# A change to a kernel

A Trainium2 kernel in raw Bass. Each change is traced through the code before it is run; then its result is given, and at the end why.

## The inputs

From the reference program:

~~~python
kernel_name = 'mk_decoder_preln_d1_seqx_r8_20c5a9'
~~~

The reference program's inputs, by name, type and shape:

~~~text
x: float32 [8, 128, 128]
ctx_1024: float32 [8, 128, 128]
L0_attn_Wq: float32 [128, 128]
L0_attn_Wk: float32 [128, 128]
L0_attn_Wv: float32 [128, 128]
L0_attn_Wo: float32 [128, 128]
L0_attn_log_c: float32 []
L0_attn_log_beta: float32 []
L0_xattn_igate_kernel: float32 [384, 4]
L0_xattn_igate_bias: float32 [4]
L0_xattn_fgate_kernel: float32 [384, 4]
L0_xattn_fgate_bias: float32 [4]
L0_xattn_outnorm_scale: float32 [128]
L0_ffn_router_w: float32 [8, 128]
L0_ffn_gate_w: float32 [8, 128, 256]
L0_ffn_gate_b: float32 [8, 256]
L0_ffn_up_w: float32 [8, 128, 256]
L0_ffn_up_b: float32 [8, 256]
L0_ffn_down_w: float32 [8, 256, 128]
L0_ffn_down_b: float32 [8, 128]
~~~

## The kernel

This version passes the check below. Parts that the changes do not touch are left out, as marked.

~~~python
import numpy as np
import concourse.bass as bass
from concourse import mybir
from contextlib import ExitStack
B, S, D = 8, 128, 128
NT = B * S
H, DH = 16, 8
XH, XD = 4, 32
E, F, FC = 8, 256, 2
CB = 4
NCH = B // CB
CT = CB * S
PB = 2
NP = B // PB
PT_ = PB * S
ACT_AT = {(13, 1): [("front", 0, 0)], (14, 2): [("front", 0, 2)], (14, 6): [("front", 0, 3)], (15, 7): [("rows", 0)],
          (17, 2): [("rows", 1)], (17, 3): [("front", 0, 4)], (17, 5): [("rows", 2), ("rows", 3), ("outs", 0)],
          (18, 6): [("outs", 1), ("outs", 2)], (19, 7): [("outs", 3)],
          (20, 2): [("back", 0, 0), ("front", 1, 0), ("front", 1, 2)],
          (20, 6): [("front", 1, 3), ("back", 0, 1), ("back", 0, 2), ("rows", 4), ("rows", 5), ("back", 0, 6), ("outs", 4), ("rows", 6)],
          (21, 1): [("outs", 5), ("back", 0, 7), ("front", 1, 4), ("rows", 7), ("outs", 6)],
          (22, 1): [("back", 0, 8)], (22, 2): [("outs", 7)], (28, 1): [("back", 1, 6)], (29, 1): [("back", 1, 7)],
          (30, 1): [("back", 1, 8)]}
DVE_AT = {(9, 5): [("stat", 0)], (10, 7): [("stat", 1)], (12, 4): [("stat", 2)], (13, 3): [("stat", 3)],
          (13, 7): [("front", 0, 1)], (14, 7): [("front", 0, 3)],
          (15, 3): [("front", 0, 4), ("front", 0, 5), ("front", 0, 6)], (16, 1): [("stat", 4)],
          (16, 5): [("front", 0, 7)], (16, 6): [("stat", 5)], (17, 1): [("rows", 0)], (17, 3): [("rows", 1)],
          (18, 7): [("rows", 2), ("rows", 3)], (20, 1): [("back", 0, 0), ("stat", 6)],
          (20, 5): [("stat", 7), ("front", 1, 1)],
          (20, 6): [("front", 1, 2), ("back", 0, 1), ("front", 1, 3), ("back", 0, 2), ("front", 1, 4), ("front", 1, 5), ("back", 0, 3), ("front", 1, 6), ("front", 1, 7), ("back", 0, 5), ("rows", 4), ("rows", 5)],
          (20, 7): [("back", 0, 6), ("rows", 6)], (21, 1): [("back", 0, 7), ("rows", 7)], (22, 1): [("back", 0, 9)],
          (24, 1): [("back", 1, 0)], (25, 2): [("back", 1, 1)], (26, 1): [("back", 1, 4)], (27, 2): [("back", 1, 5)],
          (28, 2): [("back", 1, 6)], (29, 1): [("back", 1, 7)], (36, 2): [("back", 1, 9)]}
PE_AT = {(13, 5): [("front", 0, 1)], (14, 1): [("front", 0, 2)],
         (14, 6): [("front", 0, 3), ("front", 0, 4), ("front", 0, 5)], (15, 2): [("ex", 0)], (16, 1): [("qk", 0)],
         (16, 6): [("ex", 1), ("qk", 1), ("ex", 2), ("ex", 3)], (17, 2): [("outs", 0)], (17, 4): [("qk", 2)],
         (18, 1): [("qk", 3), ("outs", 1)], (18, 5): [("outs", 2)], (19, 5): [("outs", 3)],
         (20, 2): [("front", 1, 1), ("front", 1, 2), ("front", 1, 3), ("front", 1, 4), ("front", 1, 5), ("ex", 4), ("qk", 4), ("back", 0, 5)],
         (20, 3): [("ex", 5), ("qk", 5), ("outs", 4)],
         (21, 1): [("ex", 6), ("back", 0, 6), ("qk", 6), ("outs", 5), ("ex", 7), ("qk", 7), ("outs", 6)],
         (22, 1): [("back", 0, 8), ("outs", 7), ("back", 0, 9)], (28, 1): [("back", 1, 5)],
         (29, 1): [("back", 1, 6)], (30, 1): [("back", 1, 8)], (34, 2): [("back", 1, 9)]}
POOL_BLOCKS = 2
POOL_CENTRE = 16
WAIT_BIAS = 13
WARM = (3, 6, 2, 9, 1, 5)
HALF = S // 2
NU = 2 * B
M0 = NU + 6
WS = 3
LOWS = 2 * NCH
UW = 768
SLOTS = 8
LN_EPS, ATT_EPS, HEAD_EPS = 1e-5, 1e-8, 1e-6
FAR = 1e30
C_ID = 0
C_BLK = 128
C_CM = 256
C_NSEL = 320
C_COL = C_NSEL
(K_ONE, K_C, K_G1, K_G2, K_M3, K_M36, K_EPS, K_SEPS, K_R8, K_HALF, K_1, K_HEPS, K_EPSB) = range(13)
C_IOTA = C_COL + 16
C_MEAN = C_IOTA + CB * E
C_TOT = C_MEAN + XH
B_ID = 0
B_SEL = 128
B_SEL2 = B_SEL + 8
B_MASK = B_SEL2 + 2 * S
B_SLOT = B_MASK + S
B_HEAD = B_SLOT + 2
B_NSEL = B_HEAD + XH
B_TOT = B_NSEL + CB
LN_SHIFT = float(np.exp(2 * (0.693 - 0.25)))
def constants():
    c = np.zeros((128, C_TOT), np.float32)
    p = np.arange(128)
    d = p // 4 % DH
    same = lambda f: f[:, None] == f[None, :]
    c[:, C_ID:C_ID + 128] = np.eye(128)
    c[:, C_BLK:C_BLK + 128] = same(p // 32) & same(p % 4)
    c[:, C_CM:C_CM + HALF] = np.where(np.arange(HALF)[None, :] > (p % HALF)[:, None], FAR, 0.0)
    col = c[:, C_COL:C_COL + 16]
    col[:, K_ONE] = d < 3
    col[:, K_C] = (d >= 3) & (d < 6)
    col[:, K_G1] = -1.0 * ((d < 6) & (d % 3 >= 1))
    col[:, K_G2] = -1.0 * ((d < 6) & (d % 3 == 2))
    col[:, K_M3] = d < 3
    col[:, K_M36] = (d >= 3) & (d < 6)
    col[:, K_EPS] = LN_EPS
    col[:, K_SEPS] = LN_SHIFT * ATT_EPS
    col[:, K_R8] = 8 ** -0.5
    col[:, K_HALF] = 0.5
    col[:, K_1] = 1.0
    col[:, K_HEPS] = HEAD_EPS
    for h in range(XH):
        c[:, C_MEAN + h] = -1.0 / XD * (p // XD == h)
    c[:, C_IOTA:C_MEAN] = np.tile(np.arange(E), CB)[None, :]
    b = np.zeros((128, B_TOT), np.float32)
    b[:, B_ID:B_ID + 128] = np.eye(128)
    for part in range(3):
        b[8 * part:8 * part + 8, B_SEL:B_SEL + 8] = np.eye(8)
        for i in range(2):
            for j in range(2):
                at = B_SEL2 + i * S + j * HALF
                b[8 * part + 4 * i + 2 + j, at:at + HALF] = 1.0
    b[:, B_MASK:B_MASK + S] = np.where(p[:, None] > p[None, :], -FAR, 0.0)
    b[:, B_SLOT] = d < 6
    b[:, B_SLOT + 1] = d < 3
    for h in range(XH):
        b[:, B_HEAD + h] = p % XH == h
    for n in range(CB):
        b[:, B_NSEL + n] = -1.0 * ((p % 32 < CB * XH) & (p % 32 // XH == n))
    tri = np.triu(np.ones((S, S), np.float32))
    return c, b.astype(mybir.dt.np(mybir.dt.bfloat16)), tri
def head_rows():
    p = np.arange(128)
    return (8 * (p // 32 % 2) + 2 * (p % 4) + p // 64) * DH + p // 4 % DH
def stack_rows():
    r = np.zeros((128, 4, PT_), np.float32)
    row = np.arange(128)
    r[(row // DH % SLOTS == 6) & (row % DH >= 3) & (row % DH < 6)] = 1.0
    return r.astype(mybir.dt.np(mybir.dt.bfloat16))
def decoder_layer(nc, x, ctx, ctx_t, wq_t, wk_t, wv_t, wo_t, log_c, log_beta, gates_k, gates_b,
                  norm_scale, router_t, gate_w, gate_b, up_w, up_b, down_w, down_b,
                  const_f, const_b, const_t, stack_init, no_rows, out):
    fp32, bf16, fp32r = mybir.dt.float32, mybir.dt.bfloat16, mybir.dt.float32r
    u8, u32 = mybir.dt.uint8, mybir.dt.uint32
    ALU, ACT, AX = mybir.AluOpType, mybir.ActivationFunctionType, mybir.AxisListType
    es = ExitStack()
    with es:
        def sb(name, shape, dt=fp32):
            return es.enter_context(nc.sbuf_tensor(name, shape, dt))
        def over(old, shape, dt=fp32, at=0):
            n = int(np.prod(shape[1:]))
            axes = " ".join("abcd"[:len(shape) - 1])
            flat = old[0:shape[0], at:at + n]
            flat = flat if dt == fp32 else flat.bitcast(dt)
            return flat.rearrange(f"p ({axes}) -> p {axes}", **dict(zip("abcd", shape[1:])))
        def sem(name):
            return es.enter_context(nc.semaphore(name))
        q_dram = nc.dram_tensor("q_split", [NP, 4, SLOTS, DH, 4, PT_], bf16, kind="Internal").ap()
        k_dram = nc.dram_tensor("k_split", [NP, SLOTS, 2, 2, DH, 4, PT_], bf16, kind="Internal").ap()
        n_dram = nc.dram_tensor("n_split", [NP, 2, 2, DH, 4, PT_], bf16, kind="Internal").ap()
        cf = sb("cf", [128, C_TOT])
        cb = sb("cb", [128, B_TOT], bf16)
        ident = cf[:, C_ID:C_ID + 128]
        ident_b = cb[:, B_ID:B_ID + 128]
        headblk = cf[:, C_BLK:C_BLK + 128]
        col = lambda k, p=slice(0, 128): cf[p, C_COL + k:C_COL + k + 1]
        x_sb = sb("x_sb", [128, B, D])
        x1 = x_sb
        x2 = x_sb
        wq_sb, wk_sb, wv_sb, wo_sb = (sb(n, [128, 128]) for n in ("wq_sb", "wk_sb", "wv_sb", "wo_sb"))
        par = sb("par", [128, 2])
        par_w = sb("par_w", [128, 4, 2])
        coef = sb("coef", [128, 1])
        eps_col = sb("eps_col", [128, 1])
        nbeta = sb("nbeta", [128, 1])
        ctx_sb = sb("ctx_sb", [128, B, D])
        acc = ctx_sb
        ctx1 = sb("ctx1", [128, B, XH, XD + 1])
        vmean = sb("vmean", [128, NCH, CB, XH])
        wg_raw = sb("wg_raw", [128, 3, 2 * XH])
        wg = sb("wg", [128, 3 * XH])
        gb = sb("gb", [128, 2 * XH])
        tri = sb("tri", [128, S])
        scale_row = sb("scale_row", [128, D])
        rw = sb("rw", [128, E])
        wgu = sb("wgu", [128, E, 2, F])
        gub = sb("gub", [128, 2, E * FC])
        db = sb("db", [E, D])
        bst = sb("bst", [128, 2, CB, 6])
        mv = sb("mv", [128, 2, CB, 2])
        rs = sb("rs", [128, 2, 5, CB])
        xn = sb("xn", [128, CB, D])
        xT = sb("xT", [128, NT])
        proj_mem = sb("proj_mem", [128, 8 * CT])
        qkf = over(proj_mem, [128, 2, CT])
        qk_sq = over(proj_mem, [128, 2, CT], at=2 * CT)
        wn = over(proj_mem, [128, 2, CT], at=4 * CT)
        r1 = over(proj_mem, [128, 2, CT], at=6 * CT)
        w1_mem = sb("w1_mem", [128, 2 * CT])
# ... lines 183 to 247 left out
        P1 = es.enter_context(nc.psum_tensor("P1", [128, 2, 512], fp32))
        P2 = es.enter_context(nc.psum_tensor("P2", [128, 2, 512], fp32))
        P3 = es.enter_context(nc.psum_tensor("P3", [128, 2, 512], fp32))
        PO = es.enter_context(nc.psum_tensor("PO", [128, 512], fp32))
        PM = es.enter_context(nc.psum_tensor("PM", [128, 512], fp32))
        names = ("cf_in par_in cb_in wqkv_in misc_in ctx_in exp_in stack0 out_done qsplit_done "
                 "q0_stored k0_stored n0_stored hn_done mv0_done mv1_done mv2_done r0_done xn_done tr_full xT_done v_full nrm_full qkf_done "
                 "sq_done v_done wn_done split_b split_c split_done low_done centred vmean_done gc_full coef_done init_done chain_a "
                 "chain_d chain_p d2_full n1_full e2_done l1_done sqn_done wt_done lp_done ds_done pT_done "
                 "shift_done oT_done ge_done da_done sel_done prod_done dist_done nm_done o_copied o_done "
                 "x1_done gt_done causal_done nmT_full t_full pv_done oT_full wo_full g_full pre_done l1p_done "
# ... lines 259 to 269 left out
            def __init__(self, i, k):
                self.i, self.k = i, k
            def __add__(self, d):
                return At(self.i, self.k + d)
            def __sub__(self, d):
                return At(self.i, self.k - d)
            def there(self):
                return self.i is not None or 0 <= self.k < NU
            def n(self, more=0):
                v = self.k + more
                if self.i is None:
                    return v if v > 0 else None
                assert v > 0, "a wait on a register stays above zero"
                return self.i * 4 + v
            def batch(self, more=0):
                v = 2 * (self.k // 4) + (self.k % 2) + more
                if self.i is None:
                    return v
                assert v > 0, "a wait on a register stays above zero"
                return self.i * 2 + v
            def ends_batch(self):
                return self.k % 4 >= 2 and self.there()
        def wait(eng, name, n):
            if n is None or (isinstance(n, int) and n <= 0):
                return
            eng.wait_ge(sm[name], n)
        def pass_waits(eng):
            eng.sem_inc(sm["passed"], 1)
        def steps(step, first, last):
            for s in range(first, last + 1):
                step(At(None, s))
        def linker(eng, name):
            count = [0]
            def link(ins):
                count[0] += 1
                ins.then_inc(sm[name], 1)
                eng.wait_ge(sm[name], count[0])
            return link
        NO = {(k, c): 2 * k + c for k in range(3) for c in range(NCH)}
        HG = (((0, 3), (3, 4)), ((0, 4),))
        MV = ("mv0_done", "mv1_done", "mv2_done")
        def chunk(t, c):
            return t[:, c * CB:(c + 1) * CB]
        def tok(t, c, b=None):
            return t[:, c * CT:(c + 1) * CT] if b is None else t[:, c * CT + b * S:c * CT + (b + 1) * S]
        def wide(t, *shape):
            return t.broadcast_to(list(shape))
# ... lines 317 to 333 left out
        def joint_bank(t):
            return PO[:, 384:512] if t.k == NU - 1 else PM[:, 0:128]
        def front_banks(c):
            return (P1[:, 0, :], P1[:, 1, :]) if c == 0 else (P3[:, 0, :], P3[:, 1, :])
        def rows_bank(c):
            return PM[:, :] if c == 0 else P3[:, 0, :]
        def exp_bank(m):
            return P1[:, m % 2, :] if m < CB else P3[:, 0, :]
        def qk_bank(m):
            return P2[:, 0, :] if m < CB else PM[:, :]
        def cross_bank(m):
            return P2[:, 1, :] if m < CB else P3[:, 1, :]
        def back_banks(c):
            return (P1[:, 0, :], P1[:, 1, :]) if c == 0 else (P3[:, 0, :], P3[:, 1, :])
        def router_banks(c):
            return (PO[:, :], PO[:, :]) if c == 0 else (P3[:, 0, :], P3[:, 1, :])
        def y_bank(z, b):
            if z < 2 * E - 1:
                return PO[:, b * D:(b + 1) * D]
            return (PM[:, 0:D], P3[:, 0, 0:D], P3[:, 1, 0:D], PO[:, 0:D])[b]
        @block.sync
        def _(sp):
# ... lines 356 to 377 left out
            def store_q(n, done):
                sp.wait_ge(sm["qsplit_done"], n // 2 + 1)
                sp.wait_ge(sm["low_done"], n // 2 * 2 + 2)
                cols = slice(n % 2 * PT_, (n % 2 + 1) * PT_)
                for jk in range(4):
                    rows = slice(jk * 32, (jk + 1) * 32)
                    sp.dma_start(q_dram[n, jk].rearrange("s d g t -> (d g) s t"),
                                 split[n // 2][rows, 0, :, cols]).then_inc(done, 16)
            def store_kn(n, k_done, n_done):
                sp.wait_ge(sm["split_done"], n // 2 + 1)
                cols = slice(n % 2 * PT_, (n % 2 + 1) * PT_)
                sp.dma_start(k_dram[n].rearrange("s j k d g t -> (j k d g) s t"),
                             split[n // 2][:, 1, :, cols]).then_inc(k_done, 16)
                sp.dma_start(n_dram[n].rearrange("j k d g t -> (j k d g) t"), nsl[:, n // 2, cols]).then_inc(n_done, 16)
            def next_stack(bp, k):
                sp.wait_ge(sm["d2_full"], bp * 4 + (2 * k - 2))
                sp.wait_ge(sm["n1_full"], bp * 4 + (2 * k - 2))
                load_stack(sp, bp, k)
# ... lines 396 to 474 left out
            def blocks(c):
                pool.wait_ge(sm["xblk_zero"], 16 * (c + 1))
                pool.wait_ge(sm["xT_done"], NO[1, c] + 1)
                for h in range(XH):
                    r = slice(h * XD, (h + 1) * XD)
                    link(pool.tensor_copy(xblk[c][r, :, h, :], tok(xT, c)[r, :].rearrange("p (b s) -> p b s", b=CB)))
                pool.sem_inc(sm["blk_done"], 1)
            def centre(c):
                pool.wait_ge(sm["ctx_in"], 32)
                pool.wait_ge(sm["vmean_done"], c + 1)
                pool.tensor_tensor(chunk(ctx1, c)[:, :, :, 0:XD], chunk(ctx_sb, c).rearrange("p b (h d) -> p b h d", h=XH),
                                   vmean[:, c, :, :].unsqueeze(3).broadcast_to([128, CB, XH, XD]), ALU.add).then_inc(sm["centred"], 1)
# ... lines 487 to 493 left out
            def prepare(z):
                w = wgu[:, z % E, :, :].rearrange("p g f -> p (g f)")
                hi = whi[z % WS][:, :, :].rearrange("p g f -> p (g f)")
                lo = wlo[z % WS][:, :, :].rearrange("p g f -> p (g f)")
                if z >= WS:
                    pool.wait_ge(sm["gu_full"], 2 * (z - WS) + 2)
                pool.tensor_copy(hi, w).then_inc(sm["whi_done"], 1)
                pool.wait_ge(sm["whi_done"], z + 1)
                pass_waits(pool)
                pool.tensor_tensor(lo, w, hi, ALU.subtract).then_inc(sm["w_ready"], 1)
            def add(z):
                pool.wait_ge(sm["y_done"], z + 1)
                if z == 0:
                    pool.wait_ge(sm["acc_done"], 1)
                wait(pool, "added", z)
                pool.tensor_tensor(chunk(acc, 0), chunk(acc, 0), yw[:, :, :], ALU.add).then_inc(sm["added"], 1)
# ... lines 510 to 518 left out
        def _(act):
            link = linker(act, "chain_a")
            A = act.activation
            act.preload_act_table_set("natural_log_exp_and_others")
            def parameters():
                act.wait_ge(sm["cf_in"], 16)
                act.wait_ge(sm["par_in"], 32)
                link(A(par_w[:, 0, :], par[:, :], ACT.Abs))
                link(A(par_w[:, 1, :], par_w[:, 0, :], ACT.Exp, scale=-1.0))
                A(par_w[:, 2, :], par_w[:, 1, :], ACT.Ln, bias=col(K_1)).then_inc(sm["par_ln"], 1)
            def rstd_start(n, var, eps, done, before, store):
                act.wait_ge(sm[before], n)
                link(A(store[0], var, ACT.Ln, bias=eps))
                A(store[1], store[0], ACT.Exp, scale=-0.5).then_inc(sm[done], 1)
            def norm_rstd(k, c):
                n = NO[k, c]
                wait(act, "xn_done", CB * (n - 1))
                rstd_start(CB * (c + 1), mv[:, n % 2, :, 1], eps_col[:, :], "r0_done", MV[k],
                           (rs[:, n % 2, 0, :], rs[:, n % 2, 1, :]))
            def evacuate_xT(n, src, dst):
                act.wait_ge(sm["tr_full"], n + 1)
                A(dst, src, ACT.Copy).then_inc(sm["xT_done"], 1)
# ... lines 541 to 545 left out
            for c in range(NCH):
# ... lines 547 to 566 left out
                for k in range(2):
                    va = vab[:, c * CB:(c + 1) * CB, k, 0:72].rearrange("p b (h n) -> p b h n", n=DH + 1)
                    A(va[:, :, :, 0:DH], P3[:, 0, :].rearrange("p (b k h n) -> p b k h n", b=CB, k=2, h=8)[:, :, k, :, :],
                      ACT.Copy)
                    for i in range(2):
                        vb = vab[:, c * CB:(c + 1) * CB, k, 72 + 36 * i:108 + 36 * i].rearrange(
                            "p b (j q n) -> p b j q n", j=2, q=2)
                        lo = P3[0:HALF, 0, :].rearrange("p (b m q j n) -> p b m q j n", b=CB, m=4, q=2, j=2)
                        hi = P3[HALF:128, 1, 0:256].rearrange("p (b m j n) -> p b m j n", b=CB, m=4, j=2)
                        A(vb[0:HALF, :, :, 0, 0:DH], lo[:, :, 2 * k + i, 0, :, :], ACT.Copy)
                        last = A(vb[HALF:128, :, :, 1, 0:DH], hi[:, :, 2 * k + i, :, :], ACT.Copy)
                last.then_inc(sm["v_done"], 1)
            def at(s, place):
                stages = dict(front=front, rows=rows, outs=outs, back=back)
                for stage, *which in ACT_AT.get((s, place), ()):
                    stages[stage](*which)
            def step(s):
                k_ = s.k
                u, t = s + 1, s - 3
                p = u.k % 2
                ps1, ps2 = (P[:, :, 0:384] for P in (P1, P2))
                def row(t, w=None):
                    r = t[:, :] if w is None else t[:, w, :]
                    return r.rearrange("p (i n) -> p i n", i=2)
# ... lines 591 to 595 left out
                if u.there():
                    wait(act, "e2_done", u.n(1))
                    wait(act, "da_done", u.n(-1))
                    A(l1[:, p, :], e2[:, p, :], ACT.Ln, scale=LN_SHIFT, bias=LN_SHIFT * ATT_EPS).then_inc(sm["l1_done"], 1)
                at(k_, 1)
                if t.there():
                    wait(act, "t_full", t.n(1))
                    wait(act, "pv_done", t.n(-1))
                    if t.k == 0:
                        act.wait_ge(sm["low_done"], LOWS)
                        act.wait_ge(sm["split_done"], LOWS // 2)
                    A(row(pT, t.k % 2), P3[:, :, 0:384], ACT.Exp, scale=nbeta[:, :]).then_inc(sm["pT_done"], 1)
                x = s - 5
                if x.ends_batch():
                    act.wait_ge(sm["oT_full"], x.batch(1))
                    wait(act, "wo_full", x.batch())
                    A(oT[:, :], joint_bank(x), ACT.Copy).then_inc(sm["oT_done"], 1)
                at(k_, 2)
                if u.there():
                    wait(act, "n1_full", u.n(1))
                    wait(act, "wt_done", u.n())
                    A(row(sqn), ps2, ACT.Square, scale=8 ** -0.5, bias=8 ** -0.5).then_inc(sm["sqn_done"], 1)
                at(k_, 3)
                if s.there():
                    wait(act, "prod_done", s.n(1))
                    wait(act, "ds_done", s.n())
                    A(lp[:, :], prod[:, s.k % 2, :], ACT.Ln, scale=16.0).then_inc(sm["lp_done"], 1)
                at(k_, 4)
                if u.there():
                    wait(act, "sqn_done", u.n(1))
                    wait(act, "prod_done", u.n(-1))
                    A(wt[:, p, :], sqn[:, :], ACT.Square, bias=0.5).then_inc(sm["wt_done"], 1)
                at(k_, 5)
                t = s - 2
                if t.there():
                    wait(act, "nmT_full", t.n(1))
                    wait(act, "t_full", t.n())
                    A(shift[0:24, :], PM[0:24, 0:64].bitcast(bf16), ACT.Copy).then_inc(sm["shift_done"], 1)
                at(k_, 6)
                if s.there():
                    wait(act, "lp_done", s.n(1))
                    wait(act, "t_full", s.n(-3))
                    A(dist[:, s.k % 4, :], lp[:, :], ACT.Exp, scale=0.5).then_inc(sm["ds_done"], 1)
                at(k_, 7)
            def front(c, k):
                n = NO[1, c]
# ... lines 642 to 655 left out
            def rows(m):
                act.wait_ge(sm["ex_full"], m + 1)
                wait(act, "cT_done", m - 1)
                for h in range(XH):
                    at_ = m % CB * XH + h
                    last = A(dT[:, m % 2, h, :], exp_bank(m)[:, h * S:(h + 1) * S], ACT.Exp,
                             bias=aT[:, m // CB, at_:at_ + 1])
                last.then_inc(sm["dT_done"], 1)
            def outs(m):
                act.wait_ge(sm["hh_full"], m + 1)
                if m == CB:
                    act.wait_ge(sm["mv2_done"], CB)
                heads = cross_bank(m)[:, 0:132].rearrange("p (h n) -> p h n", h=XH)
                A(hs[:, m % CB, :, :], heads, ACT.Copy)
                A(hq[:, m % CB * XH:(m % CB + 1) * XH, :], heads[:, :, 0:XD], ACT.Square).then_inc(sm["hs_done"], 1)
# ... lines 671 to 688 left out
            def silu(z):
                for f in range(FC):
                    one = z % E * FC + f
                    act.wait_ge(sm["gu_full"], z * 2 + f + 1)
                    wait(act, "h_done", z * 2 + f - 1)
                    A(sil[:, f, :], (P1, P2)[f][:, 0, :], ACT.Silu, bias=gub[:, 0, one:one + 1]).then_inc(sm["sil_done"], 1)
            def scaled(z):
                act.wait_ge(sm["y_full"], z + 1)
                act.wait_ge(sm["wts_done"], 1)
                wait(act, "added", z)
                for b in range(CB):
                    last = A(yw[:, b, :], PO[:, b * D:(b + 1) * D], ACT.Copy, scale=wts[:, b, z:z + 1])
                last.then_inc(sm["y_done"], 1)
            steps(step, -1, NU + 4)
# ... lines 703 to 710 left out
        def _(dve):
            link = linker(dve, "chain_d")
            V = dve
            V.memset(sq_[0][:, :, :, :], 0.0)
            V.memset(sq_[1][:, :, :, :], 0.0).then_inc(sm["zeroed"], 1)
            def parameters():
                dve.wait_ge(sm["par_in"], 32)
                dve.wait_ge(sm["cf_in"], 16)
                link(V.tensor_scalar(par_w[:, 3, :], par[:, :], 0.0, None, ALU.max))
                dve.wait_ge(sm["par_ln"], 1)
                link(V.tensor_tensor(par_w[:, 3, :], par_w[:, 3, :], par_w[:, 2, :], ALU.add))
                V.tensor_scalar(nbeta[:, :], par_w[:, 3, 1:2], 0.5, -0.25, ALU.add, ALU.mult)
                V.scalar_tensor_tensor(coef[:, :], par_w[:, 3, 0:1], col(K_C), col(K_ONE), ALU.mult,
                                       ALU.add).then_inc(sm["coef_done"], 1)
            def refine(var, eps, r0, t, r):
                link(V.tensor_tensor(t, r0, r0, ALU.mult))
                link(V.scalar_tensor_tensor(t, var, eps, t, ALU.add, ALU.mult))
                link(V.tensor_scalar(t, t, -0.5, 1.5, ALU.mult, ALU.add))
                link(V.tensor_tensor(r, r0, t, ALU.mult))
            def inverse_root(var, eps, t, half, r):
                i32 = mybir.dt.int32
                link(V.tensor_scalar(t, var, eps, None, ALU.add))
                V.tensor_scalar(half, var, eps, -0.5, ALU.add, ALU.mult)
                link(V.tensor_scalar(r.bitcast(i32), t.bitcast(i32), 1, None, ALU.logical_shift_right))
                link(V.tensor_scalar(r.bitcast(i32), r.bitcast(i32), -1, 0x5F3759DF, ALU.mult, ALU.add))
                for _ in range(3):
                    link(V.tensor_tensor(t, r, r, ALU.mult))
                    link(V.tensor_tensor(t, t, half, ALU.mult))
                    link(V.scalar_tensor_tensor(r, t, 1.5, r, ALU.add, ALU.mult))
            def norm_stats(k, src, c):
                p = NO[k, c] % 2
                for b in range(CB):
                    last = V.bn_stats(bst[:, p, b, :], src[:, c * CB + b, :])
                link(last)
                for b in range(CB):
                    V.bn_aggr(mv[:, p, b, :], bst[:, p, b, :]).then_inc(sm[MV[k]], 1)
            def norm_rows(n, src, c):
                p = n % 2
                if n != NO[2, 1]:
                    dve.wait_ge(sm["r0_done"], n + 1)
                    refine(mv[:, p, :, 1], LN_EPS, rs[:, p, 1, :], rs[:, p, 2, :], rs[:, p, 4, :])
                wait(dve, "tr_full", n)
                for b in range(CB):
                    V.tensor_scalar(xn[:, b, :], src[:, c * CB + b, :], mv[:, p, b, 0:1], rs[:, p, 4, b:b + 1],
                                    ALU.subtract, ALU.mult).then_inc(sm["xn_done"], 1)
# ... lines 756 to 764 left out
            for c in range(NCH):
# ... lines 766 to 785 left out
                V.tensor_scalar(nsl[:, c, :], ksl[:, :], col(K_M36), None, ALU.mult).then_inc(sm["split_done"], 1)
            def at(s, place):
                stages = dict(front=front, rows=rows, back=back, stat=stat)
                for stage, *which in DVE_AT.get((s, place), ()):
                    stages[stage](*which)
            def step(s):
                k_ = s.k
                def row(t, w):
                    return t[:, w, :].rearrange("p (i n) -> p i n", i=2)
# ... lines 795 to 797 left out
                if t.ends_batch():
                    wait(dve, "pv_done", t.n(1))
                    bl = t.k % 2
                    if bl:
                        wait(dve, "o_done", t.batch())
                    o = PO[:, bl * 144:(bl + 1) * 144].rearrange("p (h n) -> p h n", n=DH + 1)
                    V.tensor_copy(o_sb[:, :, :], o).then_inc(sm["o_copied"], 1)
                if s.there():
# ... lines 806 to 809 left out
                    V.scalar_tensor_tensor(row(da, p), row(l1, p), 2.0, n1, ALU.mult, ALU.add).then_inc(sm["da_done"], 1)
                at(k_, 1)
                if s.there():
                    wait(dve, "ge_done", s.n(1))
# ... lines 814 to 816 left out
                if t.ends_batch():
                    dve.wait_ge(sm["o_copied"], t.batch(1))
                    V.reciprocal(o_rec[:, :], o_sb[:, :, DH]).then_inc(sm["o_rec_done"], 1)
                at(k_, 2)
                if low.there():
                    wait(dve, "causal_done", low.n(1))
# ... lines 823 to 827 left out
                    V.tensor_reduce(m[:, :, 2:4], d[:, :, 256:384].rearrange("p i (j n) -> p i j n", j=2), AX.X, ALU.min,
                                    negate=True).then_inc(sm["nm0_done"], 1)
                at(k_, 3)
                if s.there():
                    wait(dve, "sel_done", s.n(1))
# ... lines 833 to 835 left out
                if t.ends_batch():
                    dve.wait_ge(sm["o_rec_done"], t.batch(1))
                    V.tensor_tensor(o_n[:, bl, :, :], o_sb[:, :, 0:DH],
                                    o_rec[:, :].unsqueeze(2).broadcast_to([128, H, DH]), ALU.mult).then_inc(sm["o_done"], 1)
                at(k_, 4)
                if low.there():
                    wait(dve, "nm0_done", low.n(1))
# ... lines 843 to 850 left out
                if near.there():
                    wait(dve, "e2_done", near.n(1))
                    wait(dve, "sel_done", near.n(-1))
                    V.tensor_scalar(m_ge[:, near.k % 2, :], e2[:, near.k % 2, :], ATT_EPS, 0.01, ALU.add,
                                    ALU.is_ge).then_inc(sm["ge_done"], 1)
                at(k_, 5)
                if low.there():
                    wait(dve, "nm1_done", low.n(1))
                    V.tensor_tensor(nm[:, low.k % 2, 2, :], nm[:, low.k % 2, 1, :], nm_top[:, low.k % 2, 8:16],
                                    ALU.subtract).then_inc(sm["nm_done"], 1)
                at(k_, 6)
                if far.there():
                    wait(dve, "ds_done", far.n(1))
# ... lines 864 to 866 left out
                    V.copy_predicated(dist[:, far.k % 4, :], m_gt[:, far.k % 2, :], da[:, far.k % 2, :]).then_inc(sm["dist_done"], 1)
                at(k_, 7)
            def stat(b):
                p = NO[1, b // CB] % 2
                dve.wait_ge(sm["x1_done"], b + 1)
                link(V.bn_stats(bst[:, p, b % CB, :], x1[:, b, :]))
                V.bn_aggr(mv[:, p, b % CB, :], bst[:, p, b % CB, :]).then_inc(sm["mv1_done"], 1)
            def front(c, k):
                n = NO[1, c]
                f = [gf[:, c, i, :].rearrange("p (b h) -> p b h", b=CB) for i in range(4)]
                G = front_banks(c)[1]
# ... lines 878 to 900 left out
                if k == 6:
                    dve.wait_ge(sm["ar_full"], c + 1)
                    R = front_banks(c)[0][0:CB * XH, 0:S]
# ... lines 904 to 916 left out
            def rows(m):
                dve.wait_ge(sm["qk2_full"], m + 1)
                dve.wait_ge(sm["dT_done"], m + 1)
                wait(dve, "hh_full", m - 1)
                V.scalar_tensor_tensor(cT[:, m % 2].rearrange("p h s -> p (h s)"), qk_bank(m), XD ** -0.5,
                                       dT[:, m % 2].rearrange("p h s -> p (h s)"), ALU.mult,
                                       ALU.mult).then_inc(sm["cT_done"], 1)
# ... lines 924 to 941 left out
                some = slice(b0 * XH, b1 * XH)
                count = g + 1 if c == 0 else len(HG[0]) + g + 1
                if c == 0:
                    dve.wait_ge(sm["hr_done"], g + 1)
                    refine(hst[:, 2, some], HEAD_EPS, hst[:, 4, some], hst[:, 6, some], hst[:, 7, some])
                else:
                    dve.wait_ge(sm["hvar_done"], count)
                    inverse_root(hst[:, 2, some], HEAD_EPS, hst[:, 6, some], hst[:, 3, some], hst[:, 7, some])
                link(V.tensor_tensor(hst[:, 7, some], hst[:, 7, some], hden[:, 2, some], ALU.mult))
                dve.wait_ge(sm["hn_done"], count)
                link(V.tensor_tensor(hn[:, some, :], hn[:, some, :],
                                     hst[:, 7, some].unsqueeze(2).broadcast_to([128, (b1 - b0) * XH, XD]), ALU.mult))
                t = slice(c * CB + b0, c * CB + b1)
                link(V.tensor_tensor(x2[:, t, :], x1[:, t, :], hn[:, some, :].rearrange("p (b h) n -> p b (h n)", h=XH), ALU.add))
                p = NO[2, c] % 2
                for b in range(b0, b1):
                    last = V.bn_stats(bst[:, p, b, :], x2[:, c * CB + b, :])
                link(last)
                for b in range(b0, b1):
                    V.bn_aggr(mv[:, p, b, :], bst[:, p, b, :]).then_inc(sm[MV[2]], 1)
            def back(c, k):
                n = NO[2, c]
                if k < 4 and k // 2 < len(HG[c]):
                    (spread, joined)[k % 2](c, k // 2)
                if k == 4:
                    dve.wait_ge(sm["mv2_done"], CB * (c + 1))
                    inverse_root(mv[:, n % 2, :, 1], LN_EPS, rs[:, n % 2, 2, :], rs[:, n % 2, 0, :], rs[:, n % 2, 4, :])
                if k == 5:
                    norm_rows(n, x2, c)
                if k == 6:
                    dve.wait_ge(sm["xhi_done"], c + 1)
                    V.tensor_tensor(tok(xlo, c), tok(x3T, c), tok(xhi, c), ALU.subtract).then_inc(sm["xhl_done"], 1)
                if k == 7:
                    dve.wait_ge(sm["lg_full"], c + 1)
                    V.tensor_copy(lg[:, :, :], back_banks(c)[1][:, 0:CB * E].rearrange("p (b e) -> p b e", b=CB)).then_inc(sm["lg_done"], 1)
                    dve.wait_ge(sm["lg_done"], c + 1)
                    for b in range(CB):
                        last = V.max(top[:, b, :], lg[:, b, :])
                    link(last)
                    for b in range(CB):
                        V.max_index(topi[:, b, :], top[:, b, :], lg[:, b, :])
                    all_ = [128, CB, E]
                    link(V.tensor_tensor(rt[:, 1, :, :], lg[:, :, :], top[:, :, 0:1].broadcast_to(all_), ALU.subtract))
                    V.tensor_copy(rt[:, 0, :, 0:2], topi[:, :, 0:2]).then_inc(sm["re_done"], 1)
                    dve.wait_ge(sm["re_done"], c + 1)
                    iota = cf[:, C_IOTA:C_IOTA + CB * E].rearrange("p (b e) -> p b e", b=CB)
                    V.tensor_tensor(rt[:, 3, :, :], iota, rt[:, 0, :, 0:1].broadcast_to(all_), ALU.is_equal)
                    link(V.tensor_tensor(rt[:, 4, :, :], iota, rt[:, 0, :, 1:2].broadcast_to(all_), ALU.is_equal))
                    link(V.tensor_tensor(rt[:, 3, :, :], rt[:, 3, :, :], rt[:, 4, :, :], ALU.add))
                    dve.wait_ge(sm["rexp_done"], c + 1)
                    link(V.tensor_tensor(rt[:, 4, :, :], rt[:, 2, :, :], rt[:, 3, :, :], ALU.mult))
                    V.tensor_reduce(rsum[:, 0, :], rt[:, 2, :, :], AX.X, ALU.add)
                    link(V.tensor_reduce(rsum[:, 1, :], rt[:, 4, :, :], AX.X, ALU.add))
                    link(V.scalar_tensor_tensor(rsum[:, 2, :], rsum[:, 0, :], 1e-9, rsum[:, 1, :], ALU.mult, ALU.add))
                    link(V.reciprocal(rsum[:, 3, :], rsum[:, 2, :]))
                    V.tensor_tensor(chunk(wts, c), rt[:, 4, :, :], rsum[:, 3, :].unsqueeze(2).broadcast_to(all_), ALU.mult).then_inc(sm["wts_done"], 1)
                if k == 9:
                    dve.wait_ge(sm["bias_full"], c + 1)
                    if c == 1:
                        dve.wait_ge(sm["y_done"], WAIT_BIAS + 1)
                    V.tensor_tensor(chunk(acc, c), chunk(x2 if c == 0 else acc, c), router_banks(c)[1].rearrange("p (b d) -> p b d", b=CB),
                                    ALU.add).then_inc(sm["acc_done"], 1)
            def hidden(z):
                for f in range(FC):
                    one = z % E * FC + f
                    dve.wait_ge(sm["sil_done"], z * 2 + f + 1)
                    wait(dve, "y_full", z - 1)
                    V.scalar_tensor_tensor(hT[:, z % 2 * 2 + f, :], (P1, P2)[f][:, 1, :], gub[:, 1, one:one + 1],
                                           sil[:, f, :], ALU.add, ALU.mult).then_inc(sm["h_done"], 1)
            def weigh(z):
                c, e = z // E, z % E
                final = z == 2 * E - 1
                if not final:
                    dve.wait_ge(sm["y_full"], z + 1)
                wait(dve, "y_done", z)
                wait(dve, "acc_done", 2 if z > WAIT_BIAS else 0)
                for b in range(CB):
                    t = c * CB + b
                    if final:
                        dve.wait_ge(sm["y_full"], z + 1 + b)
                    last = V.scalar_tensor_tensor(acc[:, t, :], y_bank(z, b), wts[:, t, e:e + 1],
                                                  (x2 if e == 0 else acc)[:, t, :], ALU.mult, ALU.add)
                    if final:
                        last.then_inc(sm["y_done"], 1)
                if not final:
                    last.then_inc(sm["y_done"], 1)
            steps(step, -1, NU + 4)
            at(M0 - 1, 1)
            for z in range(2 * E):
                hidden(z)
                at(M0 + z, 1)
                if z > E:
                    weigh(z - 1)
                at(M0 + z, 2)
            weigh(2 * E - 1)
        @block.tensor
        def _(pe):
            def mm(out_, lhsT, rhs, start=True, stop=True, **more):
                return nc.tensor.matmul(out_, lhsT, rhs, start=start, stop=stop, **more)
            def transpose_rows(n, P):
                pe.wait_ge(sm["xn_done"], CB * (n + 1))
                for b in range(CB):
                    last = mm(P[:, b * S:(b + 1) * S], xn[:, b, :], ident, is_transpose=True)
                last.then_inc(sm["tr_full"], 1)
            pe.wait_ge(sm["cf_in"], 16)
            pe.wait_ge(sm["wqkv_in"], 48)
            others = wv_sb[:, :].rearrange("p (m q n) -> p m q n", m=4, q=2)[:, :, 1, :]
            for c in range(NCH):
                if c == 0:
                    transpose_rows(NO[0, 0], PM)
                pe.wait_ge(sm["xT_done"], NO[0, c] + 1)
                for s, w in enumerate((wq_sb, wk_sb)):
                    wait(pe, "sq_done", 2 * c)
                    mm(P1[:, s, :], w[:, :], tok(xT, c)).then_inc(sm["qk_full"], 1)
                if c == 0:
                    transpose_rows(NO[0, 1], PM)
                wait(pe, "v_done", c)
                for b in range(CB):
                    mm(P3[:, 0, b * S:(b + 1) * S], tok(xT, c, b), wv_sb[:, :])
                for b in range(CB):
                    last = mm(P3[HALF:128, 1, b * 64:(b + 1) * 64], tok(xT, c, b)[:, 0:HALF], others)
                last.then_inc(sm["v_full"], 1)
                wait(pe, "wn_done", 2 * c)
                for s in range(2):
                    pe.wait_ge(sm["sq_done"], 2 * c + s + 1)
                    mm(P2[:, s, :], headblk, qk_sq[:, s, :]).then_inc(sm["nrm_full"], 1)
            def scores(u, P, right, done):
                k, bl = u.k % 4 // 2, u.k % 2
                keys = bl * S
                for g in range(4):
                    i, j = g // 2, g % 2
                    q = [sq_[k][:, (g * PB + bl) * 2 + m].rearrange("p h t -> p (h t)") for m in range(2)]
                    mm(P[:, i, j * S:(j + 1) * S], q[1], right[k][:, g, keys:keys + S])
                    last = mm(P[:, i, 2 * S + j * HALF:2 * S + (j + 1) * HALF], q[0], right[k][:, g, keys:keys + HALF])
                last.then_inc(sm[done], 1)
            def pair_count(u, each):
                m = (u.k // 4 + 1) * each
                return m if u.i is None else u.i * each + m
            def at(s, place):
                stages = dict(front=front, ex=ex, qk=qk, outs=outs, back=back)
                for stage, *which in PE_AT.get((s, place), ()):
                    stages[stage](*which)
            def step(s):
                k_ = s.k
                u = s + 1
                if u.there():
                    wait(pe, "sel_done", u.n())
                    wait(pe, "wn_done", 4)
                    k = u.k % 4 // 2
                    pe.wait_ge(stack_in[k], pair_count(u, 96))
                    pass_waits(pe)
                    scores(u, P2, sn_, "n1_full")
                at(k_, 1)
                u = s + 2
                if u.there():
                    wait(pe, "e2_done", u.n())
                    k = u.k % 4 // 2
                    pe.wait_ge(stack_in[k], pair_count(u, 96))
                    pass_waits(pe)
                    scores(u, P1, sk_, "d2_full")
                t = s - 5
                if t.ends_batch():
                    pe.wait_ge(sm["oT_done"], t.batch(1))
                    mm(joint_bank(t), oT[:, :], wo_sb[:, :]).then_inc(sm["wo_full"], 1)
                at(k_, 2)
                t = s - 3
                if t.there():
                    wait(pe, "pT_done", t.n(1))
                    k, bl = t.k % 4 // 2, t.k % 2
                    b = t.k // 4 * PB + bl
                    wait(pe, "v_done", b // CB + 1)
                    v = t.k % 4
                    if v == 0:
                        o = t.batch()
                    elif v == 3:
                        o = t.batch()
                    else:
                        o = None
                    if o is not None:
                        wait(pe, "o_copied", o)
                    out_ = PO[:, bl * 144:(bl + 1) * 144]
                    for i in range(2):
                        for j in range(2):
                            for h in range(2):
                                head = 2 * (4 * k + 2 * i + j) + h
                                hl = 2 * (2 * i + j) + h
                                w = pT[:, t.k % 2, i * 384 + j * S + h * HALF:i * 384 + j * S + (h + 1) * HALF]
                                mm(out_[HALF:128, head * 9:head * 9 + 9], w, vab[:, b, k, hl * 9:hl * 9 + 9])
                        for h in range(2):
                            w = pT[:, t.k % 2, i * 384 + 2 * S + h * HALF:i * 384 + 2 * S + (h + 1) * HALF]
                            first = 2 * (4 * k + 2 * i) + h
                            dst = out_[0:HALF, first * 9:first * 9 + 36].rearrange("p (q n) -> p q n", n=18)[:, :, 0:9] \
                                if first * 9 + 36 <= 144 else None
                            if dst is None:
                                dst = out_[0:HALF, (first - 1) * 9:(first - 1) * 9 + 36].rearrange(
                                    "p (q n) -> p q n", n=18)[:, :, 9:18]
                            c0 = 72 + 36 * i + 18 * h
                            last = mm(dst, w, vab[:, b, k, c0:c0 + 18].rearrange("p (q n) -> p q n", q=2))
                    last.then_inc(sm["pv_done"], 1)
                at(k_, 3)
                t = s - 2
                if t.there():
                    wait(pe, "nm_done", t.n(1))
                    wait(pe, "shift_done", t.n())
                    if s.k == 14:
                        pe.wait_ge(sm["xT_done"], NO[1, 0] + 1)
                    x_ = s - 5
                    if x_.ends_batch():
                        wait(pe, "x1_done", x_.batch(1))
                    mm(PM[0:24, 0:64].bitcast(bf16), nm_top[:, t.k % 2, :], ident_b,
                       is_transpose=True).then_inc(sm["nmT_full"], 1)
                at(k_, 4)
                t = s - 2
                if t.there():
                    wait(pe, "shift_done", t.n(1))
                    wait(pe, "pT_done", t.n())
                    for i in range(2):
                        for q in range(3):
                            cols = slice(q * S, (q + 1) * S)
                            mm(P3[:, i, cols], dist[:, t.k % 4, i * 384 + q * S:i * 384 + (q + 1) * S], ident,
                               stop=False, is_transpose=True)
                            c0 = B_SEL + 4 * i + q
                            pick = cb[:, c0:c0 + 1].to_broadcast([128, S]) if q < 2 \
                                else cb[:, B_SEL2 + i * S:B_SEL2 + (i + 1) * S]
                            last = mm(P3[:, i, cols], pick, shift[:, :], start=False)
                    last.then_inc(sm["t_full"], 1)
                at(k_, 5)
                t = s - 4
                if t.ends_batch():
                    pe.wait_ge(sm["o_done"], t.batch(1))
                    u2 = s - 2
                    if u2.there():
                        wait(pe, "shift_done", u2.n(1))
                    if t.k % 4 == 3 and t.k < NU - 1:
                        pe.wait_ge(sm["x1_done"], t.batch())
                    mm(joint_bank(t), o_n[:, t.k % 2, :, :].rearrange("p h n -> p (h n)"), ident, is_transpose=True).then_inc(sm["oT_full"], 1)
                at(k_, 6)
            pe.wait_ge(sm["init_done"], 2)
            pe.wait_ge(sm["wg_done"], 1)
            pe.wait_ge(sm["cb_in"], 16)
            pe.wait_ge(sm["misc_in"], 144)
            def of_context(c):
                G = front_banks(c)[1]
                for b in range(CB):
                    last = mm(G[:, b * 3 * XH:(b + 1) * 3 * XH], tok(ctxT, c, b), wg[:, :])
                last.then_inc(sm["gc_full"], 1)
            def stay_warm(n):
                for _ in range(n):
                    mm(P2[:, 0, :], ident_b, cb[:, 0:512])
            def front(c, k):
                Z, G = front_banks(c)
                if c == 1 and k != 1:
                    stay_warm(WARM[k])
                if k == 1:
                    if c == 1:
                        pe.wait_ge(sm["pT_done"], NU)
                        pe.wait_ge(sm["ctx_in"], 32)
                        of_context(c)
                        stay_warm(WARM[1])
                    transpose_rows(NO[1, c], rows_bank(c))
                if k == 2:
                    pe.wait_ge(sm["ctx_in"], 32)
                    pe.wait_ge(sm["xT_done"], NO[1, c] + 1)
                    pe.wait_ge(sm["e2_done"] if c == 0 else sm["pT_done"], NU)
                    if c == 0:
                        of_context(c)
                    else:
                        pe.wait_ge(sm["vmean_done"], c + 1)
                    for b in range(CB):
                        last = mm(G[:, 96 + b * 2 * XH:96 + (b + 1) * 2 * XH], tok(xT, c, b), wg_raw[:, 0, :])
                    last.then_inc(sm["g_full"], 1)
                if k == 3:
                    pe.wait_ge(sm["lf_done"], c + 1)
                    mm(G[:, 48:64], tri[:, :], gf[:, c, 2, :]).then_inc(sm["cs_full"], 1)
                if k == 4:
                    pe.wait_ge(sm["aT_done"], c + 1)
                    mm(Z[0:CB * XH, 0:S], aT[:, c, :], ident, is_transpose=True).then_inc(sm["ar_full"], 1)
                if k == 5:
                    pe.wait_ge(sm["rm_done"], c + 1)
                    mm(G[:, 64:80], runmax[0:CB * XH, c, :], ident[0:CB * XH, 0:CB * XH], is_transpose=True).then_inc(sm["rt_full"], 1)
            def ex(m):
                c, b = m // CB, m % CB
                if m == CB:
                    stay_warm(WARM[0])
                if b == 0:
                    pe.wait_ge(sm["rx_done"], c + 1)
                if c == 0 and b == 1:
                    pe.wait_ge(sm["em_done"], 1)
                if c == 0 and b >= 2:
                    pe.wait_ge(sm["dT_done"], m - 1)
                if c == 1 and b >= 1:
                    pe.wait_ge(sm["dT_done"], m)
                ahead = cb[:, B_MASK:B_MASK + S].unsqueeze(1).broadcast_to([128, XH, S])
                mm(exp_bank(m).rearrange("p (h s) -> p h s", h=XH), ident_b, ahead, stop=False)
                pick = cb[0:80, B_NSEL + b:B_NSEL + b + 1].to_broadcast([80, S])
                last = mm(exp_bank(m), pick, rblk[:, :, :].rearrange("p h s -> p (h s)"), start=False)
                last.then_inc(sm["ex_full"], 1)
            def qk(m):
                c, b = m // CB, m % CB
                if b == 0:
                    pe.wait_ge(sm["blk_done"], c + 1)
                    if c == 0:
                        pe.wait_ge(sm["sel_done"], NU)
                    else:
                        pe.wait_ge(sm["x1_done"], B)
                wait(pe, "cT_done", m)
                mm(qk_bank(m), tok(ctxT, c, b), xblk[c][:, b].rearrange("p h s -> p (h s)")).then_inc(sm["qk2_full"], 1)
            def outs(m):
                if m % CB == 0:
                    pe.wait_ge(sm["centred"], m // CB + 1)
                if m == CB:
                    pe.wait_ge(sm["em_done"], 2)
                pe.wait_ge(sm["cT_done"], m + 1)
                wait(pe, "hs_done", m)
                for h in range(XH):
                    last = mm(cross_bank(m)[:, h * 33:(h + 1) * 33], cT[:, m % 2, h, :], ctx1[:, m, h, :])
                last.then_inc(sm["hh_full"], 1)
            def back(c, k):
                T, U = back_banks(c)
                W, V = router_banks(c)
                if k == 5:
                    pe.wait_ge(sm["dT_done"], CB * (c + 1))
                    transpose_rows(NO[2, c], T)
                if k == 6:
                    pe.wait_ge(sm["xT_done"], NO[2, c] + 1)
                    for b in range(CB):
                        last = mm(U[:, b * E:(b + 1) * E], tok(x3T, c, b), rw[:, :])
                    last.then_inc(sm["lg_full"], 1)
                if k == 8:
                    pe.wait_ge(sm["wts_done"], c + 1)
                    if c == 0:
                        pe.wait_ge(sm["x1_done"], B)
                    for b in range(CB):
                        last = mm(W[0:E, b * S:(b + 1) * S], wts[:, c * CB + b, :], ident, is_transpose=True)
                    last.then_inc(sm["wT_full"], 1)
                if k == 9:
                    pe.wait_ge(sm["lg_done"], c + 1)
                    pe.wait_ge(sm["wT_done"], c + 1)
                    for b in range(CB):
                        last = mm(V[:, b * D:(b + 1) * D], wtsT[:, b * S:(b + 1) * S], db[:, :])
                    last.then_inc(sm["bias_full"], 1)
            def gate_up(z):
                c = z // E
                pe.wait_ge(sm["w_ready"], z + 1)
                if z == 0:
                    pe.wait_ge(sm["exp_in"], 48)
                    pe.wait_ge(sm["lg_done"], 1)
                    pe.wait_ge(sm["xT_done"], NO[2, 0] + 1)
                    pe.wait_ge(sm["hs_done"], CB)
                if z == c * E:
                    pe.wait_ge(sm["xhl_done"], c + 1)
                for f in range(FC):
                    wait(pe, "h_done", z * 2 + f - 1)
                    P = (P1, P2)[f]
# ... lines 1296 to 1328 left out
def kernel(**inputs):
# ... lines 1330 to 1353 left out
    args = [nc.dram_tensor(n, v.shape, mybir.dt.from_np(v.dtype), kind="ExternalInput").ap() for n, v in arrays.items()]
    out = nc.dram_tensor("out", (B, S, D), mybir.dt.float32, kind="ExternalOutput").ap()
# ... lines 1356 to 1359 left out
~~~

## The check

Each version is built for the chip and then run in the instruction-level simulator with its race detector on. The run must end, and the outputs must be finite and agree with the reference within bounds. A version can fail by a data race, a semaphore race, a deadlock, NaN or inf, wrong values, a read of memory that it has not written, or a refusal by the build. The simulator fills memory that was never written with NaN and refuses most reads of bytes that still belong to an earlier tile.

## Change 1, to the kernel above

~~~diff
--- before.py
+++ after.py
@@ -44,6 +44,8 @@
 POOL_CENTRE = 16
 WAIT_BIAS = 13
 WARM = (3, 6, 2, 9, 1, 5)
+FILL_UNITS = (10, 16)
+FILL = (10, 4)
 HALF = S // 2
 NU = 2 * B
 M0 = NU + 6
@@ -1074,6 +1076,10 @@
                     mm(P[:, i, j * S:(j + 1) * S], q[1], right[k][:, g, keys:keys + S])
                     last = mm(P[:, i, 2 * S + j * HALF:2 * S + (j + 1) * HALF], q[0], right[k][:, g, keys:keys + HALF])
                 last.then_inc(sm[done], 1)
+            def fill(k, place):
+                if FILL_UNITS[0] <= k <= FILL_UNITS[1]:
+                    for _ in range(FILL[place]):
+                        mm((PO, P3[:, 1, :])[place][:, 384:512], ident_b, ident_b)
             def pair_count(u, each):
                 m = (u.k // 4 + 1) * each
                 return m if u.i is None else u.i * each + m
@@ -1106,7 +1112,6 @@
                 at(k_, 2)
                 t = s - 3
                 if t.there():
-                    wait(pe, "pT_done", t.n(1))
                     k, bl = t.k % 4 // 2, t.k % 2
                     b = t.k // 4 * PB + bl
                     wait(pe, "v_done", b // CB + 1)
@@ -1119,6 +1124,8 @@
                         o = None
                     if o is not None:
                         wait(pe, "o_copied", o)
+                    fill(k_, 0)
+                    wait(pe, "pT_done", t.n(1))
                     out_ = PO[:, bl * 144:(bl + 1) * 144]
                     for i in range(2):
                         for j in range(2):
@@ -1153,8 +1160,9 @@
                 at(k_, 4)
                 t = s - 2
                 if t.there():
+                    wait(pe, "pT_done", t.n())
+                    fill(k_, 1)
                     wait(pe, "shift_done", t.n(1))
-                    wait(pe, "pT_done", t.n())
                     for i in range(2):
                         for q in range(3):
                             cols = slice(q * S, (q + 1) * S)
~~~

### Trace

1. Hunks in order.
 - Constants `FILL_UNITS = (10, 16)` and `FILL = (10, 4)` are added.
 - `fill(k, place)` is new on TensorE. It writes 128 columns, 384:512, of bank `PO` (place 0) or of `P3[:, 1, :]` (place 1), reading `ident_b` twice and incrementing nothing.
 - In `step`, the `pT_done` wait for `t = s - 3` moves below the `v_done` and `o_copied` waits, with `fill(k_, 0)` in front of it.
 - For `t = s - 2`, `pT_done` at `t.n()` now precedes `shift_done`, with `fill(k_, 1)` between them.

2. Operands. `ident_b` is bf16 `[128, 128]`, output is fp32 `[128, 128]` in PSUM. Columns 384:512 end exactly at the 2 KiB bank edge, so each matmul stays in one bank. `ident_b` comes from `cb`. Does anything order its load before the first fill? `pe.wait_ge(sm["cb_in"], 16)` stands among the waits after the definition of `step`, and the nmT transpose in the steps uses `ident_b` too. The call of the steps on this queue falls in left-out lines, but the fills run only from step 10, after `nmT_full` transposes of earlier steps have used the same operand.

3. Index argument. `k_ = s.k` is an integer because `steps` builds `At(None, s)`. The local `k` is reassigned at place 3, but the call passes `k_`. Fills run for steps 10 to 16: 10 in `PO` and 4 in `P3` per step, with t.k = 7 to 13 at place 3 and 8 to 14 at place 4.

4. Can a `PO` fill meet the VectorE copy `V.tensor_copy(o_sb[:, :, :], o)`? The copy reads columns 0:288, yet the bank is shared, and the Trainium skill's PSUM page says different columns of a bank still collide. The copy runs only for `ends_batch`, after `pv_done` reaches t.k + 1.
 - Step 10: t.k = 7, v = 3, `t.batch()` = 2*1 + 1 = 3. Copies for units 2, 3 and 6 are complete. Unit 7's copy needs `pv_done` 8, which comes after this fill.
 - Step 11: t.k = 8, v = 0, the wait is 4, so the copy of unit 7 is complete.
 - Step 12: t.k = 9, v = 1, no wait. Unit 8 does not end a batch, so no copy was released since the wait for 4.
 - Step 13: t.k = 10, v = 2, no wait. Unit 9 releases no copy either.
 - Step 14: t.k = 11, v = 3, the wait is 5, covering unit 10's copy.
 - Step 15: t.k = 12, the wait is 6. Step 16: t.k = 13, nothing outstanding.
 The fill stands after `wait(pe, "o_copied", o)` in every case, so that line closes the question without `pT_done`.

5. Other users of `PO`. `joint_bank` gives `PO[:, 384:512]` only for t.k = 15, reached from step 19. `router_banks(0)` is used from step 22. Fills stop at 16, so nothing reads their result.

6. Does a fill spoil partial results in `PO`? Its default start clears written-bits over the bank, not data, as the skill's PSUM page states. The PV matmuls each use start and stop and never add to an earlier one. Heads written at v = 0 and 1 keep their bytes.

7. `P3` bank 1. The reader is ScalarE's `A(row(pT, t.k % 2), P3[:, :, 0:384], ACT.Exp...)`. At step 10 the fill waits for `pT_done` at 8, meaning units 0 to 7 are read. Unit 8 needs `t_full` 9, which is issued later. At step 13 the wait is 11, unit 11 unreleased; at step 16 the wait is 14, unit 14 unreleased. Place 3 already waits for the same count, (s-3)+1 = s-2.

8. Other readers of `P3` in steps 10 to 16: front, ex and outs for c = 0 use `P1`, `P2` and `PM`; chunk 1 work in `P3` begins at step 20. Initial `v` evacuation is covered by `v_done` waits, the count being 2 for b of 4 and up.

9. Can the fill split an accumulation group in `P3`? The transpose with `stop=False` and the following `start=False` matmul are adjacent in the loop, after both the fill and the `shift_done` wait. The previous unit's groups were finished before `t_full`. No open group is cut.

10. Deadlock from reordering? The same values are all still required before PV and before the transposes, and no TensorE increment was moved across a wait. `pT_done` for t = s-3 depends on `t_full`, issued a step earlier. `shift_done` depends on `nmT_full`, issued at place 3. No new cycle arises.

11. Removed cover: PV reads `pT` only after the relocated `wait(pe, "pT_done", t.n(1))`, which directly precedes the head loops. Transposes and the `shift` read still follow `shift_done` at t.n(1).

12. Forecast: no fault found. The riskiest access is the `PO` fill at v = 3 beside VectorE's copy of unit v = 2, closed by `wait(pe, "o_copied", o)` with o = `t.batch()`. Left-out lines of the VectorE step hold only the definition of its `t`, which its waits bound anyway.

Verdict before the run: it passes the check (chance of passing: 94 in 100).

### Result

The version passed the check. It also gave the right result on a Trainium2 chip.

## Why change 1 passed

A near version failed with a data race:

~~~text
PsumBankConflict: PSUM bank conflict (core 0): Activation READ(P3) and the earlier PE WRITE(P3) both use PSUM bank 5, partitions 0-31, and nothing orders them: the earlier instruction is PE instruction #416 and engine Activation is only synchronized with PE instructions through #408.
Prior Instruction I-3003 :  PE Matmult out=[dt.float32@P3_set+896:[[1024, 128], [1, 128]]] in=[dt.bfloat16@cb_set:[[530, 128], [1, 128]], dt.bfloat16@cb_set:[[530, 128], [1, 128]]] start_tensor_calc=True stop_tensor_calc=True tile_size=(128, 128) tile_position=(0, 0) 
[cut]
~~~

From that version to this one:

~~~diff
--- before.py
+++ after.py
@@ -46,5 +46,5 @@
 WARM = (3, 6, 2, 9, 1, 5)
 FILL_UNITS = (10, 16)
-FILL = (8, 10, 3)
+FILL = (10, 4)
 HALF = S // 2
 NU = 2 * B
@@ -1080,5 +1080,5 @@
                 if FILL_UNITS[0] <= k <= FILL_UNITS[1]:
                     for _ in range(FILL[place]):
-                        mm(P3[:, 1, 384:512], ident_b, ident_b)
+                        mm((PO, P3[:, 1, :])[place][:, 384:512], ident_b, ident_b)
             def pair_count(u, each):
                 m = (u.k // 4 + 1) * each
@@ -1092,5 +1092,4 @@
                 u = s + 1
                 if u.there():
-                    fill(k_, 0)
                     wait(pe, "sel_done", u.n())
                     wait(pe, "wn_done", 4)
@@ -1114,6 +1113,4 @@
                 t = s - 3
                 if t.there():
-                    fill(k_, 1)
-                    wait(pe, "pT_done", t.n(1))
                     k, bl = t.k % 4 // 2, t.k % 2
                     b = t.k // 4 * PB + bl
@@ -1128,4 +1125,6 @@
                     if o is not None:
                         wait(pe, "o_copied", o)
+                    fill(k_, 0)
+                    wait(pe, "pT_done", t.n(1))
                     out_ = PO[:, bl * 144:(bl + 1) * 144]
                     for i in range(2):
@@ -1162,7 +1161,7 @@
                 t = s - 2
                 if t.there():
-                    fill(k_, 2)
+                    wait(pe, "pT_done", t.n())
+                    fill(k_, 1)
                     wait(pe, "shift_done", t.n(1))
-                    wait(pe, "pT_done", t.n())
                     for i in range(2):
                         for q in range(3):
~~~

The P3 fill is the tight place. ScalarE reads `P3[:, :, 0:384]` for one unit while TensorE may already be in the next step, and columns 384:512 are in the same bank as part of that read. The PSUM skill page says disjoint columns of one bank and quadrant still collide.

`wait(pe, "pT_done", t.n())` now stands before `fill(k_, 1)`. At step 10 it asks for 8, so the reads of units 0 to 7 are done, and unit 8 has no `t_full` yet.

The near version put all fills in P3. Its `fill(k_, 0)` opened the step, and its `fill(k_, 1)` stood before `wait(pe, "pT_done", t.n(1))`. At step 10 the latest earlier wait gave 7, leaving unit 7's read free to overlap. The message fits the opening group: ScalarE is synchronized through #408, and the conflicting write is #416, eight later, as in `FILL = (8, 10, 3)`. That it is the last of the eight at step 10 is likely, not printed. Offset 896 is 512 + 384, the fill's columns.

The passing version drops the opening fill and moves the place-3 fill to `PO`, behind `wait(pe, "o_copied", o)`. That wait keeps it off VectorE's copy.

The trace in hindsight. The forecast was right. Step 7 decided it, with step 4 for `PO`; their semaphore counts recompute correctly.

Step 8 is false in "Initial `v` evacuation is covered by `v_done` waits": at step 10 t.k = 7 gives b = 3, so the newest such wait asks only for 1, not 2. What covers chunk 1 there is `pT_done` at 8, since ScalarE runs the evacuations before its steps on a FIFO queue.

Step 12's "hold only the definition of its `t`" is false: the printed VectorE step also uses `low`, `near`, `far`, `p` and `n1`, which only left-out lines can set, so those lines hold more and were not checked. Step 2 also rests partly on the left-out call of the steps. The pass settles both doubts for this build: no conflict on either bank, no race on `cb`, and no deadlock from the moved waits.

To carry over. When dummy matmuls are added to keep TensorE busy, check for each one that every other engine's released access to that whole bank, not just its columns, is already waited for at that exact point of the queue.
